# A change to a kernel

A Trainium2 kernel in Tile. Each change is traced through the code before it is run; then its result is given, and at the end why.

## The inputs

From the reference program:

~~~python
kernel_name = 'mk_gps_d1_gnn_r16_367c94'
~~~

The reference program's inputs, by name, type and shape:

~~~text
x: float32 [6250, 256]
src: int32 [100000]
dst: int32 [100000]
edge_weight: float32 [100000]
L0_gnn_W: float32 [256, 256]
L0_gnn_b: float32 [256]
L0_gnn_gamma: float32 [256]
L0_gnn_beta: float32 [256]
L0_mix_Wq: float32 [256, 256]
L0_mix_Wkv: float32 [512, 256]
L0_mix_Wproj: float32 [256, 256]
L0_mix_bproj: float32 [256]
L0_ffn_gate_w: float32 [256, 16]
L0_ffn_gate_b: float32 [16]
L0_ffn_w1: float32 [16, 256, 512]
L0_ffn_b1: float32 [16, 512]
L0_ffn_w2: float32 [16, 512, 256]
L0_ffn_b2: float32 [16, 256]
L0_ffn_gamma: float32 [256]
L0_ffn_beta: float32 [256]
~~~

## The kernel

This version passes the check below. Parts that the changes do not touch are left out, as marked.

~~~python
from contextlib import ExitStack
import concourse.bass as bass
import concourse.tile as tile
from concourse import mybir
from concourse._compat import with_exitstack
from concourse.bass import IndirectOffsetOnAxis
from concourse.masks import make_identity
F32 = mybir.dt.float32
BF = mybir.dt.bfloat16
I32 = mybir.dt.int32
I16 = mybir.dt.int16
AF = mybir.ActivationFunctionType
OP = mybir.AluOpType
AX = mybir.AxisListType
P = 128
N = 6250
D = 256
NT = (N + P - 1) // P
NFULL = N // P
GRP = 4
NG = (NT + GRP - 1) // GRP
HEAD = 32
EPS = 1e-5
E_ALL = 100000
EP = 125
EC = E_ALL // EP
BLK = 256
NB = (E_ALL + NT * (BLK - 1)) // BLK
NCOL = NB * BLK // P
DEGC = 8
NE = 16
F = 512
FJ = F // P
KB = (2 * N + NE * (BLK - 1)) // BLK
# ... lines 35 to 42 stand in the diff
    def bcast(ap, n):
        return bass.AP(tensor=ap.tensor, offset=ap.offset, ap=[[0, P], [1, n]])
    keep = ctx.enter_context(tc.tile_pool(name="keep", bufs=1))
    dram = ctx.enter_context(tc.tile_pool(name="dram", bufs=1, space=bass.MemoryType.DRAM))
    hs = dram.tile([N, D], F32, name="hs")
    slots = dram.tile([P * NCOL, 3], I32, name="slots")
    xslots = dram.tile([KB * BLK, D], F32, name="xslots")
    yslots = dram.tile([KB * BLK, D], F32, name="yslots")
    ident = keep.tile([P, P], F32, name="ident")
    make_identity(nc, ident)
    iota_row = keep.tile([P, P], F32, name="iota_row")
    nc.gpsimd.iota(iota_row, pattern=[[1, P]], base=0, channel_multiplier=0,
                   allow_small_or_imprecise_dtypes=True)
    iota_p = keep.tile([P, 1], F32, name="iota_p")
    nc.gpsimd.iota(iota_p, pattern=[[0, 1]], base=0, channel_multiplier=1,
                   allow_small_or_imprecise_dtypes=True)
    ones = keep.tile([P, P], F32, name="ones")
    v.memset(ones, 1.0)
    before = keep.tile([P, P], F32, name="before")
    v.tensor_scalar(before, iota_row, iota_p, None, op0=OP.is_gt)
    eps_t = keep.tile([P, 1], F32, name="eps_t")
    v.memset(eps_t, EPS)
    heads = keep.tile([P, P], F32, name="heads")
# ... lines 66 to 68 left out
    dinv = keep.tile([P, NT], F32, name="dinv")
    tile_off = keep.tile([P, NB], I32, name="tile_off")
    mv1 = keep.tile([P, NT, 2], F32, name="mv1")
    v.memset(mv1, 1.0)
    rs1 = keep.tile([P, NT], F32, name="rs1")
    logits = keep.tile([P, NT, NE], F32, name="logits")
    v.memset(logits, 0.0)
    w12 = keep.tile([P, NT, 2], F32, name="w12")
    slot_i = keep.tile([P, NT, 2], I32, name="slot_i")
    wrow_i = keep.tile([P, KB], I32, name="wrow_i")
    last = keep.tile([P, 2, D], F32, name="last")
    X = keep.tile([P, NT, D], F32, name="X")
    AGG = keep.tile([P, NT, D], F32, name="AGG")
    v.memset(AGG[:, NFULL, :], 0.0)
    def stats(pool, mv, src_tile):
        r = src_tile.shape[0]
        st = pool.tile([P, 6], F32, name="bnst", bufs=4)
        v.bn_stats(st[:r], src_tile)
        v.bn_aggr(mv, st[:r])
    def inv_std(pool, rs, var):
        sd = pool.tile([P, rs.shape[1]], F32, name="sd", bufs=2)
        p = rs.shape[0]
        nc.scalar.activation(sd[:p], var, AF.Sqrt, bias=eps_t[:p], scale=1.0)
# ... lines 92 to 133 stand in the diff
    packf = pack.bitcast(F32)
    addr = epool.tile([EP, EC], I32, name="addr")
    with tc.tile_pool(name="sort", bufs=1) as sp, \
            tc.tile_pool(name="sort_ps", bufs=1, space=bass.MemoryType.PSUM) as sps:
        dst_i = sp.tile([EP, EC], I32, name="dst_i")
        src_i = sp.tile([EP, EC], I32, name="src_i")
        ew_t = sp.tile([EP, EC], F32, name="ew_t")
        nc.sync.dma_start(dst_i, dst.rearrange("(p c) -> p c", p=EP))
        nc.scalar.dma_start(src_i, src.rearrange("(p c) -> p c", p=EP))
        nc.scalar.dma_start(ew_t, ew.rearrange("(p c) -> p c", p=EP))
        empty = sp.tile([P, NCOL * 3], I32, name="empty")
        v.memset(empty, 0)
        nc.sync.dma_start(slots.rearrange("(p c) w -> p (c w)", p=P), empty)
        zero = empty.bitcast(F32)[:, :8 * D].rearrange("p (q c) -> p q c", q=8)
        for s in range(0, KB * BLK, 8 * P):
            nc.scalar.dma_start(xslots[s:s + 8 * P, :].rearrange("(p q) c -> p q c", q=8), zero)
        nc.scalar.dma_start(last[:, 0, :], bcast(f_gamma, D))
        nc.scalar.dma_start(last[:, 1, :], bcast(f_beta, D))
        for t0 in range(0, NFULL, 8):
            nc.sync.dma_start(X[:, t0:t0 + 8, :],
                              x[t0 * P:(t0 + 8) * P, :].rearrange("(t p) c -> p t c", p=P))
        nc.sync.dma_start(X[:rows(NFULL), NFULL, :], x[NFULL * P:, :])
        tid_i = sp.tile([EP, EC], I32, name="tid_i")
        v.tensor_scalar(tid_i, dst_i, 7, None, op0=OP.logical_shift_right)
        tid = sp.tile([EP, EC], BF, name="tid")
        v.tensor_copy(tid, tid_i)
        loc_i = sp.tile([EP, EC], I32, name="loc_i")
        v.tensor_scalar(loc_i, dst_i, P - 1, None, op0=OP.bitwise_and)
        v.tensor_copy(pack[:, :, 0], src_i)
        v.tensor_copy(packf[:, :, 1], loc_i)
# ... lines 164 to 170 stand in the diff
        v.tensor_scalar(loc_i, pos_i, P - 1, None, op0=OP.bitwise_and)
        v.tensor_scalar(tid_i, pos_i, 7, None, op0=OP.logical_shift_right)
        v.scalar_tensor_tensor(addr, loc_i, float(NCOL), tid_i, op0=OP.mult, op1=OP.add)
        for c in range(EC):
            s = nc.gpsimd.indirect_dma_start(
                out=slots, out_offset=IndirectOffsetOnAxis(ap=addr[:, c:c + 1], axis=0),
                in_=pack[:, c, :], in_offset=None)
            tc.declare_no_dep(s.ins, group="edges",
                              reason="every edge has a slot of its own")
            tc.add_to_no_dep_group("edges", s.ins)
        deg = sps.tile([P, 64], F32, name="deg")
        for c0 in range(0, EC, DEGC):
            loc = sp.tile([EP, DEGC, P], F32, name="loc", bufs=2)
            v.tensor_tensor(loc, packf[:, c0:c0 + DEGC, 1:2].to_broadcast([EP, DEGC, P]),
                            iota_row[:EP, None, :].to_broadcast([EP, DEGC, P]), op=OP.is_equal)
            wt = sp.tile([EP, DEGC, NT], F32, name="wt", bufs=2)
# ... lines 187 to 202 left out
    with tc.tile_pool(name="proj", bufs=2) as wp, \
            tc.tile_pool(name="proj_ps", bufs=2, space=bass.MemoryType.PSUM) as ps, \
            tc.tile_pool(name="ctx_ps", bufs=1, space=bass.MemoryType.PSUM) as cps:
        def weight(ap, n, name):
            w = wp.tile([P, 2, n], F32, name=name, bufs=1)
            nc.scalar.dma_start(w, ap.rearrange("(k p) n -> p k n", p=P))
            return w
        w_sb = weight(W, D, "w_sb")
        wq_sb = weight(wqT, D, "wq_sb")
        wkv_sb = weight(wkvT, 2 * D, "wkv_sb")
        vaug = []
        for i in range(2):
            va = wp.tile([P, 2, P + 1], F32, name=f"vaug{i}", bufs=1)
            v.memset(va[:, :, P:], 1.0)
            vaug.append(va)
# ... lines 218 to 231 stand in the diff
                normalise(xn[:r], X[:r, t, :], mv1[:r, t, :], rs1[:r, t:t + 1])
                tp = ps.tile([P, 2, P], F32, name="tp")
                for k in range(2):
                    nc.tensor.transpose(tp[:, k, :r], xn[:r, k * P:(k + 1) * P], ident[:r, :r])
                nc.scalar.copy(xnT[:, :, o:o + r], tp[:, :, :r])
                kv = ps.tile([P, 2 * D], F32, name="kv")
                for k in range(2):
                    nc.tensor.matmul(kv[:r], xnT[:, k, o:o + r], wkv_sb[:, k, :],
                                     start=(k == 0), stop=(k == 1))
                va = vaug[t % 2]
                nc.scalar.copy(va[:r, :, :P], kv[:r, D:].rearrange("p (j e) -> p j e", j=2))
                kf = wp.tile([P, D], F32, name="kf")
                elu1(kf[:r], kv[:r, :D], [P, D], "ke")
                hp = ps.tile([P, 512], F32, name="qh")
# ... lines 246 to 259 left out
                nc.sync.dma_start(hs[t0 * P:t0 * P + n, :].rearrange("(t p) c -> p t c", p=P),
                                  AGG[:, t0:t1, :])
            else:
                for t in range(t0, t1):
                    nc.sync.dma_start(hs[t * P:t * P + rows(t), :], AGG[:rows(t), t, :])
        ctx_bd = wp.tile([P, 2, P], F32, name="ctx_bd", bufs=1)
        sum_bd = wp.tile([P, 2, P], F32, name="sum_bd", bufs=1)
        for j in range(2):
            v.tensor_mul(ctx_bd[:, j, :], ctx_ps[j][:, :P], heads)
            v.tensor_scalar(sum_bd[:, j, :], heads, ctx_ps[j][:, P:P + 1], None, op0=OP.mult)
        for g in range(NG):
            n0, n1 = g * 512, min(N, (g + 1) * 512)
            n = n1 - n0
            for j in range(2):
                num = ps.tile([P, 512], F32, name="kv")
# ... lines 275 to 281 stand in the diff
    edge.close()
    with tc.tile_pool(name="msg", bufs=4) as mp, \
            tc.tile_pool(name="msg_ps", bufs=4, space=bass.MemoryType.PSUM) as ps:
        es = mp.tile([P, NCOL, 3], I32, name="es", bufs=1)
        nc.sync.dma_start(es.rearrange("p c w -> p (c w)"),
                          slots.rearrange("(p c) w -> p (c w)", p=P))
        esf = es.bitcast(F32)
        offs = []
        for k in range(NB):
            if k % 8 == 0:
                n = min(8, NB - k)
                _, offs = nc.values_load_multi_w_load_instructions(
                    tile_off[0:1, k:k + n], engines=[mybir.EngineType.DVE], min_val=0,
                    max_val=(NT - 1) * D,
                    skip_runtime_bounds_check_because="a block's bucket is 0 to NT - 1 by its count")
            part = ps.tile([P, D], F32, name="part")
            for u in range(2):
                c = 2 * k + u
                hrow = mp.tile([P, D], F32, name="hrow", bufs=8)
# ... lines 301 to 303 left out
                hot = mp.tile([P, P], F32, name="hot")
# ... lines 305 to 309 left out
    with tc.tile_pool(name="res", bufs=3) as ep, \
            tc.tile_pool(name="res_ps", bufs=2, space=bass.MemoryType.PSUM) as ps:
        par = ep.tile([P, 4, D], F32, name="par", bufs=1)
        for i, a in enumerate((b, gamma, beta, bproj)):
            nc.scalar.dma_start(par[:, i, :], bcast(a, D))
        gb = ep.tile([P, NE], F32, name="gb", bufs=1)
        nc.scalar.dma_start(gb, bcast(gate_b, NE))
        wproj_sb = ep.tile([P, 2, D], F32, name="wproj_sb", bufs=1)
        nc.scalar.dma_start(wproj_sb, wprojT.rearrange("(k p) n -> p k n", p=P))
        gw = ep.tile([P, 2, NE], F32, name="gw", bufs=1)
        nc.scalar.dma_start(gw, gate_w.rearrange("(k p) n -> p k n", p=P))
        RG = 7
        for t0 in range(0, NT, RG):
            ts_ = range(t0, t0 + RG)
            mv = ep.tile([P, RG, 2], F32, name="mv", bufs=2)
            rs = ep.tile([P, RG], F32, name="rs", bufs=2)
# ... lines 326 to 333 left out
            mv2 = ep.tile([P, RG, 2], F32, name="mv2", bufs=2)
            rs2 = ep.tile([P, RG], F32, name="rs2", bufs=2)
# ... lines 336 to 342 left out
                xn = ep.tile([P, D], F32, name="xn")
# ... lines 344 to 346 left out
                mix = ps.tile([P, D], F32, name="mix")
# ... lines 348 to 360 left out
                tp = ps.tile([P, 2, P], F32, name="tp")
                for k in range(2):
                    nc.tensor.transpose(tp[:, k, :r], AGG[:r, t, k * P:(k + 1) * P], ident[:r, :r])
                yT = ep.tile([P, 2, P], F32, name="yT")
                nc.scalar.copy(yT[:, :, :r], tp[:, :, :r])
                gl = ps.tile([P, NE], F32, name="gl")
# ... lines 367 to 370 left out
    with tc.tile_pool(name="gate", bufs=1) as gp, \
            tc.tile_pool(name="gate_ps", bufs=1, space=bass.MemoryType.PSUM) as gps:
        full = [P, NT, NE]
        ie = iota_row[:, None, :NE].to_broadcast(full)
        key = gp.tile([P, NT, 2], F32, name="key")
        top = gp.tile([P, NT, 2], F32, name="top")
        hit = gp.tile(full, F32, name="top_hit")
# ... lines 378 to 384 left out
                v.scalar_tensor_tensor(logits, hit, -3.0e38, logits, op0=OP.mult, op1=OP.add)
        v.tensor_sub(w12[:, :, 1], top[:, :, 1], top[:, :, 0])
        ex = gp.tile([P, NT], F32, name="ex")
        nc.scalar.activation(ex, w12[:, :, 1], AF.Exp)
        den = gp.tile([P, NT], F32, name="den")
        v.tensor_scalar(den, ex, 1.0, None, op0=OP.add)
        v.reciprocal(w12[:, :, 0], den)
        v.tensor_mul(w12[:, :, 1], ex, w12[:, :, 0])
        tok = gp.tile([P, NT], F32, name="tok")
        nc.gpsimd.iota(tok, pattern=[[P, NT]], base=0, channel_multiplier=1,
                       allow_small_or_imprecise_dtypes=True)
        v.tensor_scalar(tok, tok, float(N), 64.0, op0=OP.is_ge, op1=OP.mult)
        keyb = gp.tile([P, 2 * NT], BF, name="keyb")
        v.tensor_tensor(keyb.rearrange("p (t k) -> p t k", k=2), key,
# ... lines 399 to 405 stand in the diff
            for k in range(2):
                s = nc.gpsimd.indirect_dma_start(
                    out=xslots, out_offset=IndirectOffsetOnAxis(ap=slot_i[:rows(t), t, k:k + 1], axis=0),
                    in_=AGG[:rows(t), t, :], in_offset=None)
                tc.declare_no_dep(s.ins, group="tokens",
                                  reason="every token has slots of its own")
                tc.add_to_no_dep_group("tokens", s.ins)
    with tc.tile_pool(name="ffn", bufs=2) as fp, \
            tc.tile_pool(name="ffn_ps", bufs=2, space=bass.MemoryType.PSUM) as ps:
        for k in range(KB):
            wt = fp.tile([P, WROW], F32, name="wt", bufs=3)
            nc.gpsimd.indirect_dma_start(
                out=wt, out_offset=None, in_=experts,
                in_offset=IndirectOffsetOnAxis(ap=wrow_i[:, k:k + 1], axis=0))
# ... lines 420 to 423 left out
            xs = fp.tile([P, 2, D], F32, name="xs", bufs=3)
            nc.sync.dma_start(xs, xslots[k * BLK:(k + 1) * BLK, :].rearrange("(u p) c -> p u c", p=P))
            tp = ps.tile([P, 2, BLK], F32, name="tp")
# ... lines 427 to 429 left out
            xT = fp.tile([P, 2, BLK], F32, name="xT")
            v.tensor_copy(xT, tp)
            hT = fp.tile([P, FJ, BLK], F32, name="hT")
            for j in range(FJ):
                hp = ps.tile([P, BLK], F32, name="hp")
# ... lines 435 to 440 left out
                yp = ps.tile([P, D], F32, name="yp")
# ... lines 442 to 446 left out
    with tc.tile_pool(name="fin", bufs=3) as fp:
        RG = 7
        for t0 in range(0, NT, RG):
            mv = fp.tile([P, RG, 2], F32, name="mv", bufs=2)
            rs = fp.tile([P, RG], F32, name="rs", bufs=2)
# ... lines 452 to 456 left out
                    part = fp.tile([P, D], F32, name="part", bufs=6)
# ... lines 458 to 477 left out
    w1, b1 = a["L0_ffn_w1"], a["L0_ffn_b1"]
    w2, b2 = a["L0_ffn_w2"], a["L0_ffn_b2"]
    experts = np.concatenate([
        w1.reshape(NE, 2, P, F).transpose(0, 2, 1, 3).reshape(NE, P, 2 * F),
        w2.reshape(NE, FJ, P, D).transpose(0, 2, 1, 3).reshape(NE, P, FJ * D),
        b1.reshape(NE, FJ, P).transpose(0, 2, 1),
        np.broadcast_to(b2[:, None, :], (NE, P, D)),
    ], axis=2).reshape(NE * P, WROW)
# ... lines 486 to 504 left out
~~~

## The check

Each version is built for the chip and then run in the instruction-level simulator with its race detector on. The run must end, and the outputs must be finite and agree with the reference within bounds. A version can fail by a data race, a semaphore race, a deadlock, NaN or inf, wrong values, a read of memory that it has not written, or a refusal by the build. The simulator fills memory that was never written with NaN and refuses most reads of bytes that still belong to an earlier tile. Tile gives a tile its slot at its first write; tiles of one tag take their slots in the order in which the code first writes them, while other ready work may be reordered; a deadlock over slots is found when the kernel is built.

## Change 1, to the kernel above

~~~diff
--- before.py
+++ after.py
@@ -35,8 +35,558 @@
 WROW = 2 * F + FJ * D + FJ + D
 def rows(t):
     return min(P, N - t * P)
+def bucket(nc, pool, psum, key, n_buckets, n_blocks, pos, blk_of, ones, before):
+    v = nc.vector
+    p, n = key.shape
+    cnt = pool.tile([p, n_buckets], F32, name="cnt")
+    one_b = pool.tile([p, n], BF, name="one_b")
+    v.memset(one_b, 1.0)
+    v.memset(pos, 1.0)
+    for t in range(n_buckets):
+        hit = pool.tile([p, n], BF, name="hit", bufs=3)
+        v.tensor_scalar(hit, key, float(t), None, op0=OP.is_equal, op1=OP.add,
+                        accum_out=cnt[:, t:t + 1])
+    tot = psum.tile([p, 64], F32, name="tot")
+    nc.tensor.matmul(tot[:, :n_buckets], ones[:p, :p], cnt, start=True, stop=True)
+    pre = psum.tile([p, 64], F32, name="pre")
+    nc.tensor.matmul(pre[:, :n_buckets], before[:p, :p], cnt, start=True, stop=True)
+    nblk_i = pool.tile([p, n_buckets], I32, name="nblk_i")
+    v.tensor_scalar(nblk_i, tot[:, :n_buckets], float(BLK - 1), None, op0=OP.add)
+    v.tensor_scalar(nblk_i, nblk_i, 8, None, op0=OP.logical_shift_right)
+    nblk = pool.tile([p, n_buckets], F32, name="nblk")
+    v.tensor_copy(nblk, nblk_i)
+    first = pool.tile([p, n_buckets], F32, name="first")
+    v.tensor_tensor_scan(first, ones[:p, :n_buckets], nblk, 0.0, op0=OP.mult, op1=OP.add)
+    v.tensor_sub(first, first, nblk)
+    base = pool.tile([p, n_buckets], F32, name="base")
+    v.scalar_tensor_tensor(base, first, float(BLK), pre[:, :n_buckets], op0=OP.mult, op1=OP.add)
+    for t in range(n_buckets):
+        hit = pool.tile([p, n], BF, name="hit", bufs=3)
+        v.tensor_scalar(hit, key, float(t), None, op0=OP.is_equal)
+        run = pool.tile([p, n], F32, name="run", bufs=2)
+        v.tensor_tensor_scan(run, one_b, hit, base[:, t:t + 1], op0=OP.mult, op1=OP.add)
+        v.copy_predicated(pos, hit.bitcast(I16), run)
+    iota_b = pool.tile([p, n_blocks], F32, name="iota_b")
+    nc.gpsimd.iota(iota_b, pattern=[[1, n_blocks]], base=0, channel_multiplier=0,
+                   allow_small_or_imprecise_dtypes=True)
+    v.memset(blk_of, 0.0)
+    for t in range(1, n_buckets):
+        v.scalar_tensor_tensor(blk_of, iota_b, first[:, t:t + 1], blk_of, op0=OP.is_ge, op1=OP.add)
+CPR = 8
+ER = (E_ALL + CPR * P - 1) // (CPR * P)
+EW = CPR * P
+NCH = (E_ALL + P - 1) // P
+NCA = ER * CPR
+WIN = 128
+HI = WIN // 16
+HB = 168
+PADC = E_ALL - (ER - 1) * EW
+def win_of(c):
+    return max(0, min(NT * P - WIN, (8 * c - 56) // 16 * 16))
+def node_blocks():
+    out, c = [], 0
+    while c < NCH:
+        base, cs = win_of(c), []
+        while c < NCH and win_of(c) + WIN <= base + 2 * P:
+            cs.append(c)
+            c += 1
+        out.append((base, win_of(cs[-1]) + WIN - base, cs))
+    return out
+def load_rows(eng, t, a):
+    n = (ER - 2) * EW
+    eng.dma_start(t[:ER - 2, :], a[:n].rearrange("(p c) -> p c", p=ER - 2))
+    eng.dma_start(t[ER - 2:ER - 1, :], a[n:n + EW].rearrange("(p c) -> p c", p=1))
+    eng.dma_start(t[ER - 1:ER, :PADC], a[n + EW:].rearrange("(p c) -> p c", p=1))
 @with_exitstack
-def gps_layer(ctx: ExitStack, tc: tile.TileContext, x, src, dst, ew, W, b, gamma, beta, wqT, wkvT,
+def gps_layer(ctx: ExitStack, tc: tile.TileContext, x, src, dst, ew, **rest):
+    nc = tc.nc
+    v = nc.vector
+    top = ctx.enter_context(tc.tile_pool(name="top", bufs=1))
+    loc_e = top.tile([ER, EW], F32, name="loc_e")
+    src_e = top.tile([ER, EW], I32, name="src_e")
+    ew_e = top.tile([ER, EW], F32, name="ew_e")
+    flag = top.tile([1, 1], I32, name="flag")
+    with tc.tile_pool(name="chk", bufs=1) as cp, \
+            tc.tile_pool(name="chk_ps", bufs=1, space=bass.MemoryType.PSUM) as cps:
+        dst_e = cp.tile([ER, EW], I32, name="dst_e")
+        v.memset(dst_e[:, PADC:], N - 50)
+        v.memset(ew_e[:, PADC:], 0.0)
+        v.memset(src_e[:, PADC:], 0)
+        load_rows(nc.sync, dst_e, dst)
+        load_rows(nc.scalar, ew_e, ew)
+        load_rows(nc.scalar, src_e, src)
+        lo = cp.tile([ER, CPR + 2], F32, name="lo")
+        nc.gpsimd.iota(lo, pattern=[[16, CPR // 2 + 1], [0, 2]], base=-64, channel_multiplier=8 * CPR,
+                       allow_small_or_imprecise_dtypes=True)
+        v.tensor_scalar(lo, lo, 0.0, float(NT * P - WIN), op0=OP.max, op1=OP.min)
+        v.tensor_tensor(loc_e.rearrange("p (j e) -> p j e", j=CPR),
+                        dst_e.rearrange("p (j e) -> p j e", j=CPR),
+                        lo[:, 1:CPR + 1, None].to_broadcast([ER, CPR, P]), op=OP.subtract)
+        ends = cp.tile([ER, 2], F32, name="ends")
+        v.tensor_reduce(ends[:, 0:1], loc_e, axis=AX.X, op=OP.max)
+        v.tensor_reduce(ends[:, 1:2], loc_e, axis=AX.X, op=OP.min)
+        outside = cp.tile([ER, 2], F32, name="outside")
+        v.tensor_scalar(outside[:, 0:1], ends[:, 0:1], float(WIN), None, op0=OP.is_ge)
+        v.tensor_scalar(outside[:, 1:2], ends[:, 1:2], 0.0, None, op0=OP.is_lt)
+        one = cp.tile([ER, 1], F32, name="one")
+        v.memset(one, 1.0)
+        n_out = cps.tile([1, 2], F32, name="n_out")
+        nc.tensor.matmul(n_out, one, outside, start=True, stop=True)
+        tot = cp.tile([1, 1], F32, name="tot")
+        v.tensor_reduce(tot, n_out, axis=AX.X, op=OP.add)
+        v.tensor_scalar(flag, tot, 0.0, None, op0=OP.is_equal)
+    ok = nc.values_load(flag[0:1, 0:1], min_val=0, max_val=1,
+                        skip_runtime_bounds_check_because="a comparison's result")
+    with tc.If(ok) as cmp:
+        windowed_layer(tc, x, loc_e, src_e, ew_e, **rest)
+    with cmp.Else():
+        general_layer(tc, x, src, dst, ew, **rest)
+@with_exitstack
+def windowed_layer(ctx: ExitStack, tc: tile.TileContext, x, loc_e, src_e, ew_e, W, b, gamma, beta,
+                   wqT, wkvT, wprojT, bproj, gate_w, gate_b, experts, f_gamma, f_beta, out):
+    nc = tc.nc
+    v = nc.vector
+    def bcast(ap, n):
+        return bass.AP(tensor=ap.tensor, offset=ap.offset, ap=[[0, P], [1, n]])
+    keep = ctx.enter_context(tc.tile_pool(name="w_keep", bufs=1))
+    dram = ctx.enter_context(tc.tile_pool(name="w_dram", bufs=1, space=bass.MemoryType.DRAM))
+    hs = dram.tile([N, D], F32, name="w_hs")
+    xslots = dram.tile([KB * BLK, D], F32, name="w_xslots")
+    yslots = dram.tile([KB * BLK, D], F32, name="w_yslots")
+    X = keep.tile([P, NT, D], F32, name="X")
+    for t0 in range(0, NFULL, 8):
+        nc.sync.dma_start(X[:, t0:t0 + 8, :],
+                          x[t0 * P:(t0 + 8) * P, :].rearrange("(t p) c -> p t c", p=P))
+    nc.sync.dma_start(X[:rows(NFULL), NFULL, :], x[NFULL * P:, :])
+    ident = keep.tile([P, P], F32, name="ident")
+    make_identity(nc, ident)
+    iota_row = keep.tile([P, P], F32, name="iota_row")
+    nc.gpsimd.iota(iota_row, pattern=[[1, P]], base=0, channel_multiplier=0,
+                   allow_small_or_imprecise_dtypes=True)
+    iota_p = keep.tile([P, 1], F32, name="iota_p")
+    nc.gpsimd.iota(iota_p, pattern=[[0, 1]], base=0, channel_multiplier=1,
+                   allow_small_or_imprecise_dtypes=True)
+    ones = keep.tile([P, P], F32, name="ones")
+    v.memset(ones, 1.0)
+    before = keep.tile([P, P], F32, name="before")
+    v.tensor_scalar(before, iota_row, iota_p, None, op0=OP.is_gt)
+    zero_b = keep.tile([P, 512], BF, name="zero_b")
+    v.memset(zero_b, 0.0)
+    eps_t = keep.tile([P, 1], F32, name="eps_t")
+    v.memset(eps_t, EPS)
+    heads = keep.tile([P, P], F32, name="heads")
+    v.memset(heads, 0.0)
+    for h in range(P // HEAD):
+        v.memset(heads[h * HEAD:(h + 1) * HEAD, h * HEAD:(h + 1) * HEAD], 1.0)
+    dinv = keep.tile([P, NT], F32, name="dinv")
+    rsd = keep.tile([P, NT], F32, name="rsd")
+    nmr = keep.tile([P, NT], F32, name="nmr")
+    mv1 = keep.tile([P, NT, 2], F32, name="mv1")
+    v.memset(mv1, 1.0)
+    rs1 = keep.tile([P, NT], F32, name="rs1")
+    nm1 = keep.tile([P, NT], F32, name="nm1")
+    mv2 = keep.tile([P, NT, 2], F32, name="mv2")
+    v.memset(mv2, 1.0)
+    rs2 = keep.tile([P, NT], F32, name="rs2")
+    logits = keep.tile([P, NT, NE], F32, name="logits")
+    v.memset(logits, 0.0)
+    w12 = keep.tile([P, NT, 2], F32, name="w12")
+    slot_i = keep.tile([P, NT, 2], I32, name="slot_i")
+    wrow_i = keep.tile([P, KB], I32, name="wrow_i")
+    last = keep.tile([P, 2, D], F32, name="last")
+    nc.scalar.dma_start(last[:, 0, :], bcast(f_gamma, D))
+    nc.scalar.dma_start(last[:, 1, :], bcast(f_beta, D))
+    loc_t = keep.tile([P, NCA], F32, name="loc_t")
+    w_t = keep.tile([P, NCA], F32, name="w_t")
+    src_t = keep.tile([P, NCA], I32, name="src_t")
+    GT = keep.tile([P, 2, NT * P], F32, name="GT")
+    v.memset(GT[:, :, N:], 0.0)
+    def stats(pool, mv, src_tile):
+        r = src_tile.shape[0]
+        st = pool.tile([P, 6], F32, name="bnst", bufs=4)
+        v.bn_stats(st[:r], src_tile)
+        v.bn_aggr(mv, st[:r])
+    def inv_std(pool, rs, var):
+        sd = pool.tile([P, rs.shape[1]], F32, name="sd", bufs=2)
+        p = rs.shape[0]
+        nc.scalar.activation(sd[:p], var, AF.Sqrt, bias=eps_t[:p], scale=1.0)
+        v.reciprocal(rs, sd[:p])
+    def normalise(dst_tile, src_tile, mv, rs):
+        v.tensor_scalar(dst_tile, src_tile, mv[:, 0:1], rs, op0=OP.subtract, op1=OP.mult)
+    with tc.tile_pool(name="deg", bufs=1) as sp, \
+            tc.tile_pool(name="deg_ps", bufs=1, space=bass.MemoryType.PSUM) as sps:
+        sf = sp.tile([ER, EW], F32, name="sf")
+        v.tensor_copy(sf, src_e)
+        loc_i = sp.tile([P, NCA], I32, name="loc_i")
+        def columns(rows_e, outs):
+            for h in range(2):
+                tp = sps.tile([P, CPR // 2, ER], F32, name="tpe", bufs=2)
+                for j in range(CPR // 2):
+                    c0 = (h * CPR // 2 + j) * P
+                    nc.tensor.transpose(tp[:, j, :], rows_e[:, c0:c0 + P], ident[:ER, :ER])
+                for o, copy in outs:
+                    copy(o.rearrange("e (p j) -> e j p", j=CPR)[:, h * CPR // 2:(h + 1) * CPR // 2, :], tp)
+        columns(loc_e, [(loc_i, v.tensor_copy), (loc_t, nc.scalar.copy)])
+        columns(ew_e, [(w_t, nc.scalar.copy)])
+        columns(sf, [(src_t, v.tensor_copy)])
+        lo_i = sp.tile([P, NCA], I32, name="lo_i")
+        hi_i = sp.tile([P, NCA], I32, name="hi_i")
+        v.tensor_scalar(lo_i, loc_i, 15, None, op0=OP.bitwise_and)
+        v.tensor_scalar(hi_i, loc_i, 4, None, op0=OP.logical_shift_right)
+        w3 = sp.tile([P, NCA, 3], BF, name="w3")
+        left = sp.tile([P, NCA], F32, name="left")
+        nc.gpsimd.tensor_copy(w3[:, :, 0], w_t)
+        nc.gpsimd.tensor_sub(left, w_t, w3[:, :, 0])
+        nc.gpsimd.tensor_copy(w3[:, :, 1], left)
+        nc.gpsimd.tensor_sub(left, left, w3[:, :, 1])
+        nc.gpsimd.tensor_copy(w3[:, :, 2], left)
+        deg = sps.tile([16, 3, 512], F32, name="deg")
+        for i in range(3):
+            nc.tensor.matmul(deg[:, i, :3 * HB], zero_b[:, :16], zero_b[:, :3 * HB], start=True, stop=False)
+        C = NCA // 16
+        for c0 in range(0, NCA, C):
+            lo1 = sp.tile([P, C, 16], BF, name="lo1", bufs=3)
+            v.tensor_tensor(lo1, lo_i[:, c0:c0 + C, None].to_broadcast([P, C, 16]),
+                            iota_row[:, None, :16].to_broadcast([P, C, 16]), op=OP.is_equal)
+            hi1 = sp.tile([P, C, HI], BF, name="hi1", bufs=3)
+            v.tensor_tensor(hi1, hi_i[:, c0:c0 + C, None].to_broadcast([P, C, HI]),
+                            iota_row[:, None, :HI].to_broadcast([P, C, HI]), op=OP.is_equal)
+            hw = sp.tile([P, C, HI, 3], BF, name="hw", bufs=3)
+            nc.gpsimd.tensor_tensor(hw, hi1[:, :, :, None].to_broadcast([P, C, HI, 3]),
+                                    w3[:, c0:c0 + C, None, :].to_broadcast([P, C, HI, 3]), op=OP.mult)
+            for c in range(c0, min(c0 + C, NCH)):
+                h0 = win_of(c) // 16
+                while h0 < win_of(c) // 16 + HI:
+                    i = h0 // HB
+                    h1 = min(win_of(c) // 16 + HI, (i + 1) * HB)
+                    o = h0 - win_of(c) // 16
+                    nc.tensor.matmul(deg[:, i, (h0 - i * HB) * 3:(h1 - i * HB) * 3], lo1[:, c - c0, :],
+                                     hw[:, c - c0, o:o + h1 - h0, :].rearrange("p h s -> p (h s)"),
+                                     start=False, stop=False)
+                    h0 = h1
+        for i in range(3):
+            nc.tensor.matmul(deg[:, i, :3 * HB], zero_b[:, :16], zero_b[:, :3 * HB], start=False, stop=True)
+        for t in range(NT):
+            stats(sp, mv1[:rows(t), t, :], X[:rows(t), t, :])
+        inv_std(sp, rs1, mv1[:, :, 1])
+        v.scalar_tensor_tensor(nm1, mv1[:, :, 0], -1.0, rs1, op0=OP.mult, op1=OP.mult)
+        deg16 = sp.tile([16, 3, HB], F32, name="deg16")
+        for i in range(3):
+            v.tensor_reduce(deg16[:, i, :], deg[:, i, :3 * HB].rearrange("p (h s) -> p h s", s=3),
+                            axis=AX.X, op=OP.add)
+        dinv16 = sp.tile([16, 3 * HB], F32, name="dinv16")
+        nc.scalar.activation(dinv16, deg16.rearrange("p i h -> p (i h)"), AF.Sqrt, bias=ones[:16, 0:1], scale=1.0)
+        v.reciprocal(dinv16, dinv16)
+        spread = sp.tile([16, 8, P], F32, name="spread")
+        v.memset(spread, 0.0)
+        for a in range(8):
+            v.tensor_copy(spread[:, a, a * 16:(a + 1) * 16], ident[:16, :16])
+        dps = sps.tile([P, NT], F32, name="dps")
+        d8 = dinv16[:, :8 * NT].rearrange("p (t a) -> p t a", a=8)
+        for a in range(8):
+            nc.tensor.matmul(dps, spread[:, a, :], d8[:, :, a], start=(a == 0), stop=(a == 7))
+        v.tensor_copy(dinv, dps)
+        v.tensor_mul(rsd, rs1, dinv)
+        v.scalar_tensor_tensor(nmr, mv1[:, :, 0], -1.0, rsd, op0=OP.mult, op1=OP.mult)
+        TG = 7
+        for t0 in range(0, NT, TG):
+            xs = sp.tile([P, TG, D], F32, name="xs_t", bufs=3)
+            for t in range(t0, t0 + TG):
+                r = rows(t)
+                o = xs[:r, t - t0, :]
+                if t % 3 == 2:
+                    nc.scalar.activation(o, X[:r, t, :], AF.Identity, bias=nmr[:r, t:t + 1], scale=rsd[:r, t:t + 1])
+                else:
+                    normalise(o, X[:r, t, :], mv1[:r, t, :], rsd[:r, t:t + 1])
+            n = min(NFULL, t0 + TG) - t0
+            nc.sync.dma_start(hs[t0 * P:(t0 + n) * P, :].rearrange("(t p) c -> p t c", p=P), xs[:, :n, :])
+            if n < TG:
+                nc.sync.dma_start(hs[NFULL * P:, :], xs[:rows(NFULL), n, :])
+            for t in range(t0, t0 + TG):
+                r = rows(t)
+                tp = sps.tile([P, 2, P], F32, name="tps", bufs=2)
+                for k in range(2):
+                    nc.tensor.transpose(tp[:, k, :r], xs[:r, t - t0, k * P:(k + 1) * P], ident[:r, :r])
+                nc.scalar.copy(GT[:, :, t * P:t * P + r], tp[:, :, :r])
+    msg = ctx.enter_context(ExitStack())
+    mp = msg.enter_context(tc.tile_pool(name="w_msg", bufs=4))
+    aps = msg.enter_context(tc.tile_pool(name="acc_ps", bufs=2, space=bass.MemoryType.PSUM))
+    ps = msg.enter_context(tc.tile_pool(name="mix_ps", bufs=5, space=bass.MemoryType.PSUM))
+    cps = msg.enter_context(tc.tile_pool(name="ctx_ps", bufs=1, space=bass.MemoryType.PSUM))
+    wp = msg.enter_context(tc.tile_pool(name="w_wts", bufs=1))
+    def bank(name):
+        return ps.tile([P, 512], F32, name=name, tag="bank")
+    def weight(ap, n, name):
+        w = wp.tile([P, 2, n], F32, name=name)
+        nc.scalar.dma_start(w, ap.rearrange("(k p) n -> p k n", p=P))
+        return w
+    wq_sb = weight(wqT, D, "wq_sb")
+    wkv_sb = weight(wkvT, 2 * D, "wkv_sb")
+    w_sb = weight(W, D, "w_sb")
+    wproj_sb = weight(wprojT, D, "wproj_sb")
+    gw = weight(gate_w, NE, "gw")
+    par = wp.tile([P, 4, D], F32, name="par")
+    for i, a in enumerate((b, gamma, beta, bproj)):
+        nc.scalar.dma_start(par[:, i, :], bcast(a, D))
+    gb = wp.tile([P, NE], F32, name="gb")
+    nc.scalar.dma_start(gb, bcast(gate_b, NE))
+    v.tensor_scalar(par[:, 1:3, :], par[:, 1:3, :], 0.5, None, op0=OP.mult)
+    vaug = []
+    for i in range(2):
+        va = wp.tile([P, 2, P + 1], F32, name=f"vaug{i}")
+        v.memset(va[:, :, P:], 1.0)
+        vaug.append(va)
+    ctx_ps = cps.tile([P, 2, 256], F32, name="ctx")
+    def elu1(dst_tile, src_ps, shape, name):
+        e = mp.tile(shape, F32, name=name, bufs=2)
+        e = e[tuple(slice(0, n) for n in src_ps.shape)]
+        v.tensor_scalar(e, src_ps, 0.0, None, op0=OP.min)
+        nc.scalar.activation(e, e, AF.Exp)
+        v.scalar_tensor_tensor(dst_tile, src_ps, 0.0, e, op0=OP.max, op1=OP.add)
+    def transposed(xn):
+        r = xn.shape[0]
+        tp = bank("tp").rearrange("p (k c) -> p k c", k=4)
+        for k in range(2):
+            nc.tensor.transpose(tp[:, k, :r], xn[:, k * P:(k + 1) * P], ident[:r, :r])
+        return tp[:, :2, :r]
+    def attend(t):
+        r = rows(t)
+        xn = mp.tile([P, D], F32, name="xn", bufs=3)
+        nc.scalar.activation(xn[:r], X[:r, t, :], AF.Identity, bias=nm1[:r, t:t + 1], scale=rs1[:r, t:t + 1])
+        xnT = mp.tile([P, 2, P], F32, name="xnT", bufs=3)
+        nc.scalar.copy(xnT[:, :, :r], transposed(xn[:r]))
+        kv = bank("kv")
+        for k in range(2):
+            nc.tensor.matmul(kv[:r], xnT[:, k, :r], wkv_sb[:, k, :], start=(k == 0), stop=(k == 1))
+        va = vaug[t % 2]
+        nc.scalar.copy(va[:r, :, :P], kv[:r, D:].rearrange("p (j e) -> p j e", j=2))
+        kf = mp.tile([P, D], F32, name="kf", bufs=2)
+        elu1(kf[:r], kv[:r, :D], [P, D], "ke")
+        for j in range(2):
+            nc.tensor.matmul(ctx_ps[:, j, :P + 1], kf[:r, j * P:(j + 1) * P], va[:r, j, :],
+                             start=(t == 0 and j == 0), stop=(t == NT - 1 and j == 1))
+    ctx_bd = wp.tile([P, 2, P], F32, name="ctx_bd")
+    sum_bd = wp.tile([P, 2, P], F32, name="sum_bd")
+    def context():
+        for j in range(2):
+            v.tensor_mul(ctx_bd[:, j, :], ctx_ps[:, j, :P], heads)
+            v.tensor_scalar(sum_bd[:, j, :], heads, ctx_ps[:, j, P:P + 1], None, op0=OP.mult)
+    def query(xns):
+        n = sum(xn.shape[0] for xn in xns)
+        xnT = mp.tile([P, 2, 2 * P], F32, name="xqT", bufs=2)
+        o = 0
+        for xn in xns:
+            r = xn.shape[0]
+            nc.scalar.copy(xnT[:, :, o:o + r], transposed(xn))
+            o += r
+        qp = bank("qp").rearrange("p (j c) -> p j c", j=2)
+        for j in range(2):
+            for k in range(2):
+                nc.tensor.matmul(qp[:, j, :n], wq_sb[:, k, j * P:(j + 1) * P], xnT[:, k, :n],
+                                 start=(k == 0), stop=(k == 1))
+        q = mp.tile([P, 2, 2 * P], F32, name="q", bufs=2)
+        elu1(q[:, :, :n], qp[:, :, :n], [P, 2, 2 * P], "qe")
+        num = bank("num").rearrange("p (j c) -> p j c", j=2)
+        den = bank("den").rearrange("p (j c) -> p j c", j=2)
+        for j in range(2):
+            nc.tensor.matmul(num[:, j, :n], ctx_bd[:, j, :], q[:, j, :n], start=True, stop=True)
+            nc.tensor.matmul(den[:, j, :n], sum_bd[:, j, :], q[:, j, :n], start=True, stop=True)
+        inv = mp.tile([P, 2, 2 * P], F32, name="qe", bufs=2)
+        v.tensor_scalar(inv[:, :, :n], den[:, :, :n], 1e-6, None, op0=OP.max)
+        v.reciprocal(inv[:, :, :n], inv[:, :, :n])
+        v.tensor_mul(q[:, :, :n], num[:, :, :n], inv[:, :, :n])
+        return q
+    def residual(ts_):
+        n = len(ts_)
+        mv = mp.tile([P, n, 2], F32, name="mv", bufs=2)
+        rs = mp.tile([P, n], F32, name="rs", bufs=2)
+        v.memset(mv, 1.0)
+        hh = []
+        for i, t in enumerate(ts_):
+            r = rows(t)
+            hp = bank("hp")
+            for k in range(2):
+                nc.tensor.matmul(hp[:r, :D], GT[:, k, t * P:t * P + r], w_sb[:, k, :], start=(k == 0), stop=(k == 1))
+            h = mp.tile([P, D], F32, name="h", bufs=4)
+            v.scalar_tensor_tensor(h[:r], hp[:r, :D], dinv[:r, t:t + 1], par[:r, 0, :], op0=OP.mult, op1=OP.add)
+            stats(mp, mv[:r, i, :], h[:r])
+            hh.append(h)
+        inv_std(mp, rs, mv[:, :, 1])
+        xns = []
+        for t in ts_:
+            r = rows(t)
+            xn = mp.tile([P, D], F32, name="xn2", bufs=4)
+            nc.scalar.activation(xn[:r], X[:r, t, :], AF.Identity, bias=nm1[:r, t:t + 1], scale=rs1[:r, t:t + 1])
+            xns.append(xn[:r])
+        q = query(xns)
+        for i, t in enumerate(ts_):
+            r, h, xn = rows(t), hh[i], xns[i]
+            v.scalar_tensor_tensor(xn, xn, 0.5, par[:r, 2, :], op0=OP.mult, op1=OP.add)
+            v.scalar_tensor_tensor(h[:r], h[:r], mv[:r, i, 0:1], par[:r, 1, :], op0=OP.subtract, op1=OP.mult)
+            v.scalar_tensor_tensor(h[:r], h[:r], rs[:r, i:i + 1], xn, op0=OP.mult, op1=OP.add)
+            x1 = X[:r, t, :]
+            v.scalar_tensor_tensor(x1, h[:r], 0.0, x1, op0=OP.max, op1=OP.add)
+            mix = bank("mix")
+            for k in range(2):
+                nc.tensor.matmul(mix[:r, :D], q[:, k, i * P:i * P + r], wproj_sb[:, k, :], start=(k == 0), stop=(k == 1))
+            m = mp.tile([P, D], F32, name="m", bufs=3)
+            v.tensor_add(m[:r], mix[:r, :D], par[:r, 3, :])
+            v.tensor_add(x1, x1, m[:r])
+            stats(mp, mv2[:r, t, :], x1)
+        inv_std(mp, rs2[:, ts_[0]:ts_[0] + n], mv2[:, ts_[0]:ts_[0] + n, 1])
+        for i, t in enumerate(ts_):
+            r = rows(t)
+            y = mp.tile([P, D], F32, name="y2", bufs=3)
+            normalise(y[:r], X[:r, t, :], mv2[:r, t, :], rs2[:r, t:t + 1])
+            yT = mp.tile([P, 2, P], F32, name="yT", bufs=2)
+            nc.scalar.copy(yT[:, :, :r], transposed(y[:r]))
+            gl = bank("gl")
+            for k in range(2):
+                nc.tensor.matmul(gl[:r, :NE], yT[:, k, :r], gw[:, k, :], start=(k == 0), stop=(k == 1))
+            v.tensor_add(logits[:r, t, :], gl[:r, :NE], gb[:r])
+    pieces = [lambda t=t: attend(t) for t in range(NT)] + [context]
+    blocks = node_blocks()
+    per = 4
+    done = 0
+    for i, (base, width, cs) in enumerate(blocks):
+        acc = aps.tile([P, 2, 2 * P], F32, name="acc")
+        nc.tensor.matmul(acc.rearrange("p k n -> p (k n)"), zero_b[:, :P], zero_b, start=True, stop=False)
+        for c in cs:
+            hrow = mp.tile([P, D], F32, name="hrow", bufs=16)
+            nc.gpsimd.indirect_dma_start(
+                out=hrow, out_offset=None, in_=hs,
+                in_offset=IndirectOffsetOnAxis(ap=src_t[:, c:c + 1], axis=0))
+            hot = mp.tile([P, WIN], F32, name="hot", bufs=6)
+            v.tensor_scalar(hot, iota_row, loc_t[:, c:c + 1], w_t[:, c:c + 1], op0=OP.is_equal, op1=OP.mult)
+            o = win_of(c) - base
+            for k in range(2):
+                nc.tensor.matmul(acc[:, k, o:o + WIN], hrow[:, k * P:(k + 1) * P], hot,
+                                 start=False, stop=False)
+        nc.tensor.matmul(acc.rearrange("p k n -> p (k n)"), zero_b[:, :P], zero_b, start=False, stop=True)
+        g = GT[:, :, base:base + width]
+        v.tensor_add(g, g, acc[:, :, :width])
+        for p in pieces[i * per:(i + 1) * per]:
+            p()
+        if (i + 1) * per >= len(pieces):
+            limit = blocks[i + 1][0] // P if i + 1 < len(blocks) else NT
+            while done < limit:
+                n = min(2, limit - done)
+                residual(range(done, done + n))
+                done += n
+    msg.close()
+    with tc.tile_pool(name="w_gate", bufs=1) as gp, \
+            tc.tile_pool(name="w_gate_ps", bufs=1, space=bass.MemoryType.PSUM) as gps:
+        full = [P, NT, NE]
+        ie = iota_row[:, None, :NE].to_broadcast(full)
+        key = gp.tile([P, NT, 2], F32, name="key")
+        top = gp.tile([P, NT, 2], F32, name="top")
+        hit = gp.tile(full, F32, name="top_hit")
+        for k in range(2):
+            v.tensor_reduce(top[:, :, k], logits, axis=AX.X, op=OP.max)
+            v.tensor_tensor(hit, logits, top[:, :, k:k + 1].to_broadcast(full), op=OP.is_lt)
+            v.scalar_tensor_tensor(hit, hit, float(NE), ie, op0=OP.mult, op1=OP.add)
+            v.tensor_reduce(key[:, :, k], hit, axis=AX.X, op=OP.min)
+            if k == 0:
+                v.tensor_tensor(hit, ie, key[:, :, 0:1].to_broadcast(full), op=OP.is_equal)
+                v.scalar_tensor_tensor(logits, hit, -3.0e38, logits, op0=OP.mult, op1=OP.add)
+        v.tensor_sub(w12[:, :, 1], top[:, :, 1], top[:, :, 0])
+        ex = gp.tile([P, NT], F32, name="ex")
+        nc.scalar.activation(ex, w12[:, :, 1], AF.Exp)
+        den = gp.tile([P, NT], F32, name="den")
+        v.tensor_scalar(den, ex, 1.0, None, op0=OP.add)
+        v.reciprocal(w12[:, :, 0], den)
+        v.tensor_mul(w12[:, :, 1], ex, w12[:, :, 0])
+        tok = gp.tile([P, NT], F32, name="tok")
+        nc.gpsimd.iota(tok, pattern=[[P, NT]], base=0, channel_multiplier=1,
+                       allow_small_or_imprecise_dtypes=True)
+        v.tensor_scalar(tok, tok, float(N), 64.0, op0=OP.is_ge, op1=OP.mult)
+        keyb = gp.tile([P, 2 * NT], BF, name="keyb")
+        v.tensor_tensor(keyb.rearrange("p (t k) -> p t k", k=2), key,
+                        tok[:, :, None].to_broadcast([P, NT, 2]), op=OP.add)
+        pos = gp.tile([P, 2 * NT], F32, name="kpos")
+        blk_of = gp.tile([P, KB], F32, name="kblk")
+        bucket(nc, gp, gps, keyb, NE, KB, pos, blk_of, ones, before)
+        v.tensor_scalar(slot_i.rearrange("p t k -> p (t k)"), pos, -1.0, None, op0=OP.add)
+        v.tensor_scalar(wrow_i, blk_of, float(P), None, op0=OP.mult)
+        for t in range(NT):
+            r = rows(t)
+            y = gp.tile([P, D], F32, name="y3", bufs=8)
+            normalise(y[:r], X[:r, t, :], mv2[:r, t, :], rs2[:r, t:t + 1])
+            for k in range(2):
+                s = nc.gpsimd.indirect_dma_start(
+                    out=xslots, out_offset=IndirectOffsetOnAxis(ap=slot_i[:r, t, k:k + 1], axis=0),
+                    in_=y[:r], in_offset=None)
+                tc.declare_no_dep(s.ins, group="w_tokens",
+                                  reason="every token has slots of its own")
+                tc.add_to_no_dep_group("w_tokens", s.ins)
+    with tc.tile_pool(name="w_ffn", bufs=2) as fp, \
+            tc.tile_pool(name="w_ffn_ps", bufs=2, space=bass.MemoryType.PSUM) as ps:
+        offs = []
+        for k in range(KB):
+            if k % 8 == 0:
+                _, offs = nc.values_load_multi_w_load_instructions(
+                    wrow_i[0:1, k:k + 8], engines=[mybir.EngineType.SP], min_val=0,
+                    max_val=(NE - 1) * P,
+                    skip_runtime_bounds_check_because="a block's expert is 0 to NE - 1 by its count")
+            wt = fp.tile([P, WROW], F32, name="wt", bufs=4)
+            nc.sync.dma_start(wt, experts[bass.ds(offs[k % 8], P), :])
+            w1 = wt[:, :2 * F].rearrange("p (c f) -> p c f", c=2)
+            w2 = wt[:, 2 * F:2 * F + FJ * D].rearrange("p (j d) -> p j d", j=FJ)
+            b1 = wt[:, 2 * F + FJ * D:2 * F + FJ * D + FJ]
+            b2 = wt[:, WROW - D:]
+            xs = fp.tile([P, 2, D], F32, name="xs", bufs=3)
+            nc.sync.dma_start(xs, xslots[k * BLK:(k + 1) * BLK, :].rearrange("(u p) c -> p u c", p=P))
+            tp = ps.tile([P, 2, BLK], F32, name="tp")
+            for u in range(2):
+                for c in range(2):
+                    nc.tensor.transpose(tp[:, c, u * P:(u + 1) * P], xs[:, u, c * P:(c + 1) * P], ident)
+            xT = fp.tile([P, 2, BLK], F32, name="xT")
+            v.tensor_copy(xT, tp)
+            hT = fp.tile([P, FJ, BLK], F32, name="hT")
+            for j in range(FJ):
+                hp = ps.tile([P, BLK], F32, name="hp", bufs=3)
+                for c in range(2):
+                    nc.tensor.matmul(hp, w1[:, c, j * P:(j + 1) * P], xT[:, c, :],
+                                     start=(c == 0), stop=(c == 1))
+                nc.scalar.activation(hT[:, j, :], hp, AF.Relu, bias=b1[:, j:j + 1], scale=1.0)
+            y = fp.tile([P, 2, D], F32, name="y")
+            for u in range(2):
+                yp = ps.tile([P, D], F32, name="yp")
+                for j in range(FJ):
+                    nc.tensor.matmul(yp, hT[:, j, u * P:(u + 1) * P], w2[:, j, :],
+                                     start=(j == 0), stop=(j == FJ - 1))
+                v.tensor_add(y[:, u, :], yp, b2)
+            nc.scalar.dma_start(yslots[k * BLK:(k + 1) * BLK, :].rearrange("(u p) c -> p u c", p=P), y)
+    with tc.tile_pool(name="w_fin", bufs=3) as fp:
+        RG = 7
+        for t0 in range(0, NT, RG):
+            mv = fp.tile([P, RG, 2], F32, name="mv", bufs=2)
+            rs = fp.tile([P, RG], F32, name="rs", bufs=2)
+            v.memset(mv, 1.0)
+            ys = []
+            for t in range(t0, t0 + RG):
+                r = rows(t)
+                y = fp.tile([P, D], F32, name="y4", bufs=2 * RG)
+                normalise(y[:r], X[:r, t, :], mv2[:r, t, :], rs2[:r, t:t + 1])
+                for k in range(2):
+                    part = fp.tile([P, D], F32, name="part", bufs=12)
+                    nc.gpsimd.indirect_dma_start(
+                        out=part[:r], out_offset=None, in_=yslots,
+                        in_offset=IndirectOffsetOnAxis(ap=slot_i[:r, t, k:k + 1], axis=0))
+                    v.scalar_tensor_tensor(y[:r], part[:r], w12[:r, t, k:k + 1], y[:r], op0=OP.mult, op1=OP.add)
+                stats(fp, mv[:r, t - t0, :], y[:r])
+                ys.append(y)
+            inv_std(fp, rs, mv[:, :, 1])
+            for t in range(t0, t0 + RG):
+                r, i = rows(t), t - t0
+                y = ys[i]
+                v.scalar_tensor_tensor(y[:r], y[:r], mv[:r, i, 0:1], last[:r, 0, :], op0=OP.subtract, op1=OP.mult)
+                v.scalar_tensor_tensor(y[:r], y[:r], rs[:r, i:i + 1], last[:r, 1, :], op0=OP.mult, op1=OP.add)
+                o = fp.tile([P, D], F32, name="o")
+                nc.gpsimd.tensor_add(o[:r], y[:r], X[:r, t, :])
+                nc.sync.dma_start(out[t * P:t * P + r, :], o[:r])
+@with_exitstack
+def general_layer(ctx: ExitStack, tc: tile.TileContext, x, src, dst, ew, W, b, gamma, beta, wqT, wkvT,
               wprojT, bproj, gate_w, gate_b, experts, f_gamma, f_beta, out):
     nc = tc.nc
     v = nc.vector
@@ -92,42 +642,6 @@
         v.reciprocal(rs, sd[:p])
     def normalise(dst_tile, src_tile, mv, rs):
         v.tensor_scalar(dst_tile, src_tile, mv[:, 0:1], rs, op0=OP.subtract, op1=OP.mult)
-    def bucket(pool, psum, key, n_buckets, n_blocks, pos, blk_of):
-        p, n = key.shape
-        cnt = pool.tile([p, n_buckets], F32, name="cnt")
-        one_b = pool.tile([p, n], BF, name="one_b")
-        v.memset(one_b, 1.0)
-        v.memset(pos, 1.0)
-        for t in range(n_buckets):
-            hit = pool.tile([p, n], BF, name="hit", bufs=3)
-            v.tensor_scalar(hit, key, float(t), None, op0=OP.is_equal, op1=OP.add,
-                            accum_out=cnt[:, t:t + 1])
-        tot = psum.tile([p, 64], F32, name="tot")
-        nc.tensor.matmul(tot[:, :n_buckets], ones[:p, :p], cnt, start=True, stop=True)
-        pre = psum.tile([p, 64], F32, name="pre")
-        nc.tensor.matmul(pre[:, :n_buckets], before[:p, :p], cnt, start=True, stop=True)
-        nblk_i = pool.tile([p, n_buckets], I32, name="nblk_i")
-        v.tensor_scalar(nblk_i, tot[:, :n_buckets], float(BLK - 1), None, op0=OP.add)
-        v.tensor_scalar(nblk_i, nblk_i, 8, None, op0=OP.logical_shift_right)
-        nblk = pool.tile([p, n_buckets], F32, name="nblk")
-        v.tensor_copy(nblk, nblk_i)
-        first = pool.tile([p, n_buckets], F32, name="first")
-        v.tensor_tensor_scan(first, ones[:p, :n_buckets], nblk, 0.0, op0=OP.mult, op1=OP.add)
-        v.tensor_sub(first, first, nblk)
-        base = pool.tile([p, n_buckets], F32, name="base")
-        v.scalar_tensor_tensor(base, first, float(BLK), pre[:, :n_buckets], op0=OP.mult, op1=OP.add)
-        for t in range(n_buckets):
-            hit = pool.tile([p, n], BF, name="hit", bufs=3)
-            v.tensor_scalar(hit, key, float(t), None, op0=OP.is_equal)
-            run = pool.tile([p, n], F32, name="run", bufs=2)
-            v.tensor_tensor_scan(run, one_b, hit, base[:, t:t + 1], op0=OP.mult, op1=OP.add)
-            v.copy_predicated(pos, hit.bitcast(I16), run)
-        iota_b = pool.tile([p, n_blocks], F32, name="iota_b")
-        nc.gpsimd.iota(iota_b, pattern=[[1, n_blocks]], base=0, channel_multiplier=0,
-                       allow_small_or_imprecise_dtypes=True)
-        v.memset(blk_of, 0.0)
-        for t in range(1, n_buckets):
-            v.scalar_tensor_tensor(blk_of, iota_b, first[:, t:t + 1], blk_of, op0=OP.is_ge, op1=OP.add)
     edge = ctx.enter_context(ExitStack())
     epool = edge.enter_context(tc.tile_pool(name="edge", bufs=1, side="right"))
     pack = epool.tile([EP, EC, 3], I32, name="pack")
@@ -164,7 +678,7 @@
         v.tensor_copy(packf[:, :, 2], ew_t)
         pos = sp.tile([EP, EC], F32, name="pos")
         blk_of = sp.tile([EP, NB], F32, name="blk_of")
-        bucket(sp, sps, tid, NT, NB, pos, blk_of)
+        bucket(nc, sp, sps, tid, NT, NB, pos, blk_of, ones, before)
         v.tensor_scalar(tile_off[:EP], blk_of, float(D), None, op0=OP.mult)
         pos_i = sp.tile([EP, EC], I32, name="pos_i")
         v.tensor_scalar(pos_i, pos, -1.0, None, op0=OP.add)
@@ -218,14 +732,14 @@
         ctx_ps = [cps.tile([P, 512], F32, name=f"ctx{j}") for j in range(2)]
         def elu1(dst_tile, src_ps, shape, name):
             r, n = src_ps.shape
-            e = wp.tile(shape, F32, name=name)
+            e = wp.tile(shape, F32, name=name, bufs=1)
             v.tensor_scalar(e[:r, :n], src_ps, 0.0, None, op0=OP.min)
             nc.scalar.activation(e[:r, :n], e[:r, :n], AF.Exp)
             v.scalar_tensor_tensor(dst_tile, src_ps, 0.0, e[:r, :n], op0=OP.max, op1=OP.add)
         for g in range(NG):
             t0, t1 = g * GRP, min(NT, (g + 1) * GRP)
             n = min(N, t1 * P) - t0 * P
-            xnT = wp.tile([P, 2, GRP * P], F32, name="xnT")
+            xnT = wp.tile([P, 2, GRP * P], F32, name="xnT", bufs=1)
             for t in range(t0, t1):
                 r, o = rows(t), (t - t0) * P
                 xn = wp.tile([P, D], F32, name="xn", bufs=3)
@@ -275,7 +789,7 @@
                 nc.tensor.matmul(num[:, :n], ctx_bd[:, j, :], qT[:, j, n0:n1], start=True, stop=True)
                 den = ps.tile([P, 512], F32, name="qh")
                 nc.tensor.matmul(den[:, :n], sum_bd[:, j, :], qT[:, j, n0:n1], start=True, stop=True)
-                inv = wp.tile([P, 512], F32, name="qe")
+                inv = wp.tile([P, 512], F32, name="qe", bufs=1)
                 v.tensor_scalar(inv[:, :n], den[:, :n], 1e-6, None, op0=OP.max)
                 v.reciprocal(inv[:, :n], inv[:, :n])
                 v.tensor_mul(qT[:, j, n0:n1], num[:, :n], inv[:, :n])
@@ -399,7 +913,7 @@
                         tok[:, :, None].to_broadcast([P, NT, 2]), op=OP.add)
         pos = gp.tile([P, 2 * NT], F32, name="kpos")
         blk_of = gp.tile([P, KB], F32, name="kblk")
-        bucket(gp, gps, keyb, NE, KB, pos, blk_of)
+        bucket(nc, gp, gps, keyb, NE, KB, pos, blk_of, ones, before)
         v.tensor_scalar(slot_i.rearrange("p t k -> p (t k)"), pos, -1.0, None, op0=OP.add)
         v.tensor_scalar(wrow_i, blk_of, float(P), iota_p, op0=OP.mult, op1=OP.add)
         for t in range(NT):
~~~

### Trace

1. Hunks in order.
- Hunk 1: `bucket` moves to module level. A new `gps_layer` loads `dst_e`, `ew_e`, `src_e` ([98, 1024], pools `top`, `chk`), computes `flag` and branches with `tc.If(ok)`. A new `windowed_layer` has DRAM tiles `w_hs`, `w_xslots`, `w_yslots` and PSUM pools `deg_ps`, `acc_ps`, `mix_ps`, `ctx_ps`, `w_gate_ps`, `w_ffn_ps`. The old body becomes `general_layer`.
- Hunk 2: the inner `bucket` is removed.
- Hunks 3 and 6: the `bucket` calls gain `nc`, `ones`, `before`.
- Hunks 4 and 5: tags `ke`, `qe`, `xnT` of pool `proj` go to `bufs=1`.

2. Constants. ER = 98, EW = 1024, NCH = 782, NCA = 784, PADC = 100000 − 99328 = 672, NT = 49, `rows(48)` = 106, KB = 16580 // 256 = 64.

3. Edge loads. Is every byte written before `loc_e` is formed? The memsets cover `[:, 672:]`. `load_rows` fills rows 0–95 and row 96 whole, and row 97 up to column 672. Together they cover the tiles. The overlapping writes are same-tile dependencies that Tile tracks.

4. Window bases. `lo[p, m]` = 64p − 64 + 16·(m // 2), read at m = j + 1.
- j = 0: 64p − 64, and `win_of(8p)` = (64p − 56) // 16 · 16 = 64p − 64.
- j = 1: 64p − 48 on both sides.
- j = 7: 64p on both sides.

Both clamp to 0..6144. Padding edges have dst 6200, base 6144, loc 56 and weight 0, so they add nothing. The branch taken depends on the drawn `dst`, which is not printed. 100000 / 6250 = 16 edges a node, or 8 nodes a chunk, matches the `8 * c` in `win_of`, so the windowed path is the expected one.

5. PSUM banks.
- `deg_ps`: `tpe` 1568 B × 2, `deg` 3, `dps` 1, `tps` 2, giving 8.
- Message phase: 2 + 5 + 1 = 8.
- `w_ffn_ps`: `tp` 2, `hp` 3, `yp` 2, giving 7.

All fit.

6. SBUF, with tiles rounded to 32 B. `top` is 12320. `w_keep`: `X` and `GT` 100352, five [P, P] tiles 2560, `iota_p` and `eps_t` 64, `zero_b` 1024, six [P, 49] tiles 1344, four [P, 49, 2] tiles 1664, `logits` 3136, `wrow_i` 256, `last` 2048, three [P, 784] tiles 9408, total 121856. The base is 134176.
- Pool `deg` adds about 65700, giving about 199900.
- `w_msg`: `hrow` 16384, five tags of 3072, three of 2048, five of 4096, small tags 320, total 58688.
- `w_wts`: 2048 × 3 + 4096 × 2 + 128 + 64 + 2112 + 2048 = 18688.

The message phase totals 211552. The Trainium skill, "SBUF — State Buffer", gives about 208 KiB usable, 212992 bytes, so the margin is 1440 bytes against an approximate limit. The total for `general_layer`, now 12320 higher, cannot be formed because `qT` stands in lines left out.

7. Accumulation. The Trainium skill, "PSUM — Partial Sum Buffer", states that a first matmul clears the written-bits of its whole bank on the 32-partition quadrants it writes, and that later matmuls add where a bit is set and overwrite where it is clear.
- `deg[:, i, :504]` and `acc` are opened by zero matmuls that cover every column used later.
- The highest h is 6144 / 16 + 8 = 392, inside 3 · 168.
- `ctx_ps` starts only at `t == 0 and j == 0`. The j = 1 group uses columns 256–384, finds its bits clear, overwrites, then adds.
- `qp`, `num`, `den`: each j group finishes before the next `start=True`, which clears bits and leaves data.

The sums are sound.

8. Operand legality. The GpSimd compute instructions touch only tiles in SBUF, `w3`, `left`, `hw`, `o`, `X` among them. Each VectorE instruction has at most one PSUM tensor input, and `ctx_ps[:, j, P:P + 1]` is a pointer scalar. The `heads` slices start at partitions 0, 32, 64, 96. `tpe` and `kv` are read by two engines, which Tile serialises within a tensor.

9. Order in the message loop. `GT[:, :, :6250]` is written by the scalar copies and `GT[:, :, N:]` by the memset, both before `tensor_add(g, g, ...)`. There are 50 pieces at 4 a block, so `context` is traced at i = 12, and `residual` first runs after it. Every `attend` has read `X` before `x1` is overwritten. `limit` = next base // 128, so no later block adds into a finished tile of `GT`. `hs` is written in seven groups of 7 tiles, the last as 6 full tiles plus 106 rows, which covers all gathered rows.

10. Slot pressure. Tag `bank` has 5 slots. `hp` and `tp` are each released by one read, and only `num` and `den` have to be live together. `h` and `xn2` hold 2 of 4. For `qe`, `e` is finished before `inv` takes the second slot. `y4` holds 7 of 14. No cycle forms.

11. `w_xslots`: who writes it before the expert loop reads it? The old body clears its `xslots` with `nc.scalar.dma_start(xslots[s:s + 8 * P, :]..., zero)` over all KB·BLK = 16384 rows. `windowed_layer` is printed whole and has no such loop. Its only writer is the scatter `out=xslots ... in_=y[:r]`, two rows a token, 12500 rows. The reader is `nc.sync.dma_start(xs, xslots[k * BLK:(k + 1) * BLK, :]...)` for k = 0..63, which takes all 16384 rows. That leaves 3884 rows with no writer.
- A block full of tokens reads clean rows.
- Each expert's last block has a tail of padding unless its count is a multiple of 256. With about 781 tokens an expert, that is near k = 3.
- Blocks past the used count are wholly unwritten.

The simulator fills such memory with NaN, so the load of `xs` reads NaN. If no read of it were refused, the transposes would carry it into `tp` and `xT`, the matmuls into `hp`, and onward to `hT`, `yp` and `yslots`. The final gather uses only real slots. Whether a PE transpose spreads a NaN row to the other tokens of its half block, the Trainium skill does not say. NaN appears on the way in either case, on every schedule.

12. Remaining places. `wrow_i` = `blk_of`·128, at most 1920, and `bass.ds(..., P)` stays inside the 2048 rows of `experts`. The 64 blocks make eight loads of 8 values. Padding tokens get key + 64, match no bucket and are not scattered. In `general_layer`, `bufs=1` only serialises: each `e`, `inv` and `xnT` is consumed before the next is written, in the printed lines. The moved `bucket` has the same body and receives the tiles it formerly captured. The call of `gps_layer`, which now needs keyword arguments, is in lines left out.

13. Weighing. A refusal for space would come first, but the sum in step 6 fits, narrowly, and the general path's sum is unknown, so it is possible only. The uncleared `w_xslots` is certain once the windowed branch runs, which the edge counts suggest. A pass needs the general branch, or NaN padding that is tolerated and stays in its own rows. The forecast is NaN loaded into `xs` from the padding rows in the expert loop, with a report as an unwritten read the nearest alternative.

Verdict before the run: it produces NaN or inf (chance of passing: 17 in 100).

### Result

The version produced NaN or inf.

~~~text
NonfiniteError: w_xslots_114 has 64256 nan elements, 98.046875%
~~~

## Trying a fix

Step 11 found this fault. The message's 64256 NaN elements at 98.046875% make 65536, one `xs` load of 256 rows from `w_xslots`: 251 unscattered, 5 scattered. The repair must zero every row before the scatter; `deg` has room, and no other windowed DRAM tile lacks a writer.

~~~diff
--- before.py
+++ after.py
@@ -216,4 +216,8 @@
     with tc.tile_pool(name="deg", bufs=1) as sp, \
             tc.tile_pool(name="deg_ps", bufs=1, space=bass.MemoryType.PSUM) as sps:
+        zero = sp.tile([P, 8, D], F32, name="zero")
+        v.memset(zero, 0.0)
+        for s in range(0, KB * BLK, 8 * P):
+            nc.scalar.dma_start(xslots[s:s + 8 * P, :].rearrange("(p q) c -> p q c", q=8), zero)
         sf = sp.tile([ER, EW], F32, name="sf")
         v.tensor_copy(sf, src_e)
~~~

Sixteen transfers of 1024 rows clear all 16384 rows, and Tile orders the later scatters after them: the no-dependency group holds only scatters. The new tile takes 8192 bytes a partition, lifting the `deg` phase to about 208100, below the 211552 of the message phase, which was built. The failing run reached the expert loop, so most earlier code has run; a fault in the expert or final loop could still show. Chance of passing: 88 in 100.

The patched version passed the check.

The run confirms the cause: with every row of `w_xslots` written before the scatter, the check passes. No later fault showed in the simulator; the patched version was not run on a chip. The patch cures the fault and undoes no part of the change. It costs 8192 bytes a partition in `deg`, whose space cannot be reused until the sixteen transfers have read `zero`. Clearing in pool `w_gate`, ahead of the scatter, should also do (not run).

## Why change 1 failed

The check's stated rule decides the case: memory that was never written holds NaN, so a whole-block load needs a writer for every row, padding included. `bucket` rounds each expert up to whole blocks of `BLK`, while the scatter fills only token rows.

Before the change, the loop `nc.scalar.dma_start(xslots[s:s + 8 * P, :]..., zero)` protected the same load.

What the padding would hold on a chip is not shown here. The final gather takes only real slots, so harm there is unsettled (not run).

The trace in hindsight. Step 11 decided it.

The name `w_xslots_114` settles the guess of step 4: the windowed branch ran. The failing run settles the doubts of steps 6 and 12: the build found space on both paths and the call of `gps_layer` works. The space of `general_layer` and that call rested on left-out lines. Step 6 calls the total of `general_layer` 12320 bytes higher; it leaves out that hunks 4 and 5 take one buffer each from `ke`, `qe` and `xnT`, so in pool `proj` the rise is smaller.

The message names the DRAM tile, so the spread into `tp`, `xT`, `hT` and `yslots` described in step 11 was not shown. Its "near k = 3" was an estimate from the mean load; a block with 5 tokens agrees with it but does not confirm it. The trace named no second fault, and the run of the patched version showed none.

To carry over. When a new path copies a scatter into padded DRAM slots followed by whole-block loads, count the rows written against the rows read, and check that something, such as a copy of the old path's clearing loop, writes the remaining rows of the new tile.
